# Moving the second layer's residual projection from the vector engine to the scalar engine, with its bias deferred to the output stage

A Trainium2 kernel in raw Bass, reviewed for correctness before it was run.

## The reference

~~~python
import numpy as np
import jax
import jax.numpy as jnp
def _softmax(x, axis=-1):
    return jax.nn.softmax(x, axis=axis)
def _gelu(x):
    return jax.nn.gelu(x, approximate=True)
def _silu(x):
    return jax.nn.silu(x)
def _sigmoid(x):
    return jax.nn.sigmoid(x)
def _layernorm(x, axis=-1, eps=1e-05):
    m = jnp.mean(x, axis=axis, keepdims=True)
    v = jnp.var(x, axis=axis, keepdims=True)
    return (x - m) / jnp.sqrt(v + eps)
def _scatter_add(tgt, idx, src, axis=0):
    return tgt.at[idx].add(src)
def _segment_sum(src, seg, n):
    return jax.ops.segment_sum(src, seg, n)
kernel_name = 'mk_gnn_resnorm_d2_gnn_r8_275127'
def setup_inputs(seed: int=0):
    np.random.seed(seed)
    _w = jnp.asarray
    def _rec_inputs():
        import jax
        import jax.numpy as jnp
        _gk = jax.random.key(seed)
        x = -0.0005121 + 1.001 * jax.random.normal(jax.random.fold_in(_gk, 1), (12500, 32), jnp.float32)
        src = jax.random.randint(jax.random.fold_in(_gk, 2), (200000,), 0, 12500, jnp.int32)
        dst = jnp.minimum((12500 * jax.random.uniform(jax.random.fold_in(_gk, 3), (200000,)) ** 2.0).astype(jnp.int32), 99999)
        _o = jnp.argsort(dst, stable=True)
        src = src[_o]
        dst = dst[_o]
        edge_attr3_2x32 = -8.16379e-05 + 0.999858 * jax.random.normal(jax.random.fold_in(_gk, 12), (200000, 2, 32), jnp.float32)
        return (x, src, dst, edge_attr3_2x32)
    x, src, dst, edge_attr3_2x32 = _rec_inputs()
    def _L0_gnn_setup():
        import jax, jax.numpy as jnp
        import numpy as np
        N_NODES = 12500
        N_EDGES = 200000
        D_IN, D_HID, D_OUT = (32, 64, 32)
        def sage_conv(x, edge_index, W_l, b_l, W_r, num_segments):
            src, dst = (edge_index[0], edge_index[1])
            agg = jax.ops.segment_sum(x[src], dst, num_segments=num_segments)
            return agg @ W_l.T + b_l + x @ W_r.T
        key = jax.random.key(seed)
        ks = jax.random.split(key, 8)
        x = jax.random.normal(ks[0], (N_NODES, D_IN), dtype=jnp.float32)
        edge_index = jax.random.randint(ks[1], (2, N_EDGES), 0, N_NODES, dtype=jnp.int64)
        s_in = 1.0 / np.sqrt(D_IN)
        s_hid = 1.0 / np.sqrt(D_HID)
        W_l_in = jax.random.normal(ks[2], (D_HID, D_IN), dtype=jnp.float32) * s_in
        b_l_in = jnp.zeros((D_HID,), dtype=jnp.float32)
        W_r_in = jax.random.normal(ks[3], (D_HID, D_IN), dtype=jnp.float32) * s_in
        W_l_out = jax.random.normal(ks[4], (D_OUT, D_HID), dtype=jnp.float32) * s_hid
        b_l_out = jnp.zeros((D_OUT,), dtype=jnp.float32)
        W_r_out = jax.random.normal(ks[5], (D_OUT, D_HID), dtype=jnp.float32) * s_hid
        return {'x': x, 'edge_index': edge_index, 'W_l_in': W_l_in, 'b_l_in': b_l_in, 'W_r_in': W_r_in, 'W_l_out': W_l_out, 'b_l_out': b_l_out, 'W_r_out': W_r_out}
    _L0_gnn_all = _L0_gnn_setup()
    _L0_gnn_in = {k: v for k, v in _L0_gnn_all.items() if k in ('W_l_in', 'b_l_in', 'W_r_in', 'W_l_out', 'b_l_out', 'W_r_out')}
    del _L0_gnn_all
    def _L1_gnn_setup():
        import jax, jax.numpy as jnp
        import numpy as np
        N = 6250
        E = 200000
        H = 2
        F = 32
        IN = 32
        OUT = 32
        NEG_SLOPE = 0.2
        key = jax.random.key(seed)
        ks = jax.random.split(key, 11)
        s = 0.1
        return {'feat': jax.random.normal(ks[0], (N, IN), jnp.float32), 'r_feat': jax.random.normal(ks[1], (E, H, F), jnp.float32), 'src': jax.random.randint(ks[2], (E,), 0, N), 'dst': jax.random.randint(ks[3], (E,), 0, N), 'W1': jax.random.normal(ks[4], (IN, OUT), jnp.float32) * s, 'b1': jnp.zeros((OUT,), jnp.float32), 'W2s': jax.random.normal(ks[5], (IN, H * F), jnp.float32) * s, 'b2s': jnp.zeros((H * F,), jnp.float32), 'W2d': jax.random.normal(ks[6], (IN, H * F), jnp.float32) * s, 'b2d': jnp.zeros((H * F,), jnp.float32), 'attn': jax.random.normal(ks[7], (1, H, F), jnp.float32) * s}
    _L1_gnn_all = _L1_gnn_setup()
    _L1_gnn_in = {k: v for k, v in _L1_gnn_all.items() if k in ('W1', 'b1', 'W2s', 'b2s', 'W2d', 'b2d', 'attn')}
    del _L1_gnn_all
    return {'x': x, 'src': src, 'dst': dst, 'edge_attr3_2x32': edge_attr3_2x32, 'L0_gnn_W_l_in': _L0_gnn_in['W_l_in'], 'L0_gnn_b_l_in': _L0_gnn_in['b_l_in'], 'L0_gnn_W_r_in': _L0_gnn_in['W_r_in'], 'L0_gnn_W_l_out': _L0_gnn_in['W_l_out'], 'L0_gnn_b_l_out': _L0_gnn_in['b_l_out'], 'L0_gnn_W_r_out': _L0_gnn_in['W_r_out'], 'L1_gnn_W1': _L1_gnn_in['W1'], 'L1_gnn_b1': _L1_gnn_in['b1'], 'L1_gnn_W2s': _L1_gnn_in['W2s'], 'L1_gnn_b2s': _L1_gnn_in['b2s'], 'L1_gnn_W2d': _L1_gnn_in['W2d'], 'L1_gnn_b2d': _L1_gnn_in['b2d'], 'L1_gnn_attn': _L1_gnn_in['attn']}
def reference(x, src, dst, edge_attr3_2x32, L0_gnn_W_l_in, L0_gnn_b_l_in, L0_gnn_W_r_in, L0_gnn_W_l_out, L0_gnn_b_l_out, L0_gnn_W_r_out, L1_gnn_W1, L1_gnn_b1, L1_gnn_W2s, L1_gnn_b2s, L1_gnn_W2d, L1_gnn_b2d, L1_gnn_attn):
    import jax
    import jax.numpy as jnp
    def _L0_gnn_ref(x, edge_index, W_l_in, b_l_in, W_r_in, W_l_out, b_l_out, W_r_out):
        import jax, jax.numpy as jnp
        import numpy as np
        N_NODES = 12500
        N_EDGES = 200000
        D_IN, D_HID, D_OUT = (32, 64, 32)
        def sage_conv(x, edge_index, W_l, b_l, W_r, num_segments):
            src, dst = (edge_index[0], edge_index[1])
            agg = jax.ops.segment_sum(x[src], dst, num_segments=num_segments)
            return agg @ W_l.T + b_l + x @ W_r.T
        n = x.shape[0]
        h = sage_conv(x, edge_index, W_l_in, b_l_in, W_r_in, n)
        h = jax.nn.relu(h)
        out = sage_conv(h, edge_index, W_l_out, b_l_out, W_r_out, n)
        return out
    def _L1_gnn_ref(feat, r_feat, src, dst, W1, b1, W2s, b2s, W2d, b2d, attn):
        import jax, jax.numpy as jnp
        import numpy as np
        N = 6250
        E = 200000
        H = 2
        F = 32
        IN = 32
        OUT = 32
        NEG_SLOPE = 0.2
        n = feat.shape[0]
        feat_src = (feat @ W2s + b2s).reshape(n, H, F)
        feat_dst = (feat @ W2d + b2d).reshape(n, H, F)
        en = feat_src[src]
        ev = feat_dst[dst]
        e = jax.nn.leaky_relu(en + ev, negative_slope=NEG_SLOPE)
        e = jnp.sum(e * attn, axis=-1, keepdims=True)
        m = jax.ops.segment_max(e, dst, num_segments=n)
        m = jnp.where(jnp.isfinite(m), m, 0.0)
        ee = jnp.exp(e - m[dst])
        denom = jax.ops.segment_sum(ee, dst, num_segments=n)
        alpha = ee / jnp.maximum(denom[dst], 1e-09)
        msg = jax.nn.softmax(en * r_feat * alpha, axis=-1)
        g_agg = jax.ops.segment_sum(msg, dst, num_segments=n)
        g_sum = jnp.sum(g_agg, axis=1)
        rst = (feat + g_sum) @ W1 + b1
        return rst
    edge_index = jnp.stack([src, dst])
    x = _layernorm(x + _L0_gnn_ref(x, edge_index, L0_gnn_W_l_in, L0_gnn_b_l_in, L0_gnn_W_r_in, L0_gnn_W_l_out, L0_gnn_b_l_out, L0_gnn_W_r_out), axis=-1)
    x = _layernorm(x + _L1_gnn_ref(x, edge_attr3_2x32, src, dst, L1_gnn_W1, L1_gnn_b1, L1_gnn_W2s, L1_gnn_b2s, L1_gnn_W2d, L1_gnn_b2d, L1_gnn_attn), axis=-1)
    return x
_drawn_inputs = setup_inputs
def setup_inputs(seed=0):
    import zlib
    import numpy as np
    out = dict(_drawn_inputs(seed))
    spreads = {'L0_gnn_b_l_in': (0.0, 0.296),
     'L0_gnn_b_l_out': (0.0, 0.8),
     'L1_gnn_b1': (0.0, 0.1),
     'L1_gnn_b2s': (0.0, 0.8),
     'L1_gnn_b2d': (0.0, 0.8)}
    factors = {'edge_attr3_2x32': 8.0, 'L1_gnn_W2s': 8.0, 'L1_gnn_W2d': 8.0, 'L1_gnn_attn': 8.0}
    for name, (base, spread) in spreads.items():
        noise = np.random.default_rng([zlib.crc32(name.encode()), seed]).standard_normal(out[name].shape)
        drawn = base * np.exp(spread * noise) if base else spread * noise
        out[name] = jnp.asarray(drawn.astype(out[name].dtype))
    for name, factor in factors.items():
        out[name] = (out[name] * factor).astype(out[name].dtype)
    return out
~~~

## The kernel before

This version passed the check below.

Parts that the change does not touch are left out, as marked.

~~~python
import concourse.bass as bass
from concourse import mybir
from concourse.alu_op_type import AluOpType as ALU
from contextlib import ExitStack
F32 = mybir.dt.float32
I32 = mybir.dt.int32
BF16 = mybir.dt.bfloat16
F16 = mybir.dt.float16
ACT = mybir.ActivationFunctionType
AX = mybir.AxisListType
DVE_ENGINE = [mybir.EngineType.DVE]
SP_ENGINE = [mybir.EngineType.SP]
P = 128
HEAD = 4
K = 4
GROUP = P * K
WINDOW = 128
SLOTS = 4
SG = 2
ST = SG * K
IG = SLOTS * SG
F = 32
HID = 64
H = 2
ROW = HID + H
PART = 7
BEFORE = 3
SROWS = 64
BIG = 1.0e38
EPS = 1e-5
SLOPE = 0.2
SCRATCH = 16432
CLAMPED = "set-up clamps the starts"
NOWHERE = 1 << 20
CLASSES = ((2, 64, 64), (3, 84, 42), (4, 64, 32), (5, 72, 24), (6, 63, 21), (7, 72, 18), (8, 80, 16), (9, 84, 14),
           (10, 96, 12), (11, 66, 11), (12, 50, 10), (13, 99, 9), (14, 18, 9), (14, 48, 8), (15, 64, 8))
FIRST_TILES = 912
HEAD_TILES = sum(tiles for _, tiles, _ in CLASSES)
WIDEST = max(span for span, _, _ in CLASSES)
ALL_HIGHS = 100
BANK = 512
RING = 4
LEAD = 2
QUARTERS = 4
# ... lines 45 to 145 left out
def build(nc, x, src, dst, edge_attr, wl_in, bl_in, wr_in, wl_out, bl_out, wr_out,
          w1, b1, w2s, b2s, w2d, b2d, attn, out):
    N, E = x.shape[0], src.shape[0]
    IT, G, J, NCH = sizes(N, E)
    LONG = K * GROUP
    NK = NCH * K
    assert NK == ALL_HIGHS
    FULLJ, RESTJ = E // LONG, E % LONG
    assert J <= P and RESTJ % K == 0 and N % K == 0
    y_dram = nc.dram_tensor("y_scratch", (NCH * GROUP, F), F32, kind="Internal").ap()
    fs_dram = nc.dram_tensor("fs_scratch", (NCH * GROUP, ROW), F32, kind="Internal").ap()
    fd_dram = nc.dram_tensor("fd_scratch", (NCH * GROUP, ROW), F32, kind="Internal").ap()
    en_dram = nc.dram_tensor("en_scratch", (IT * SLOTS, P, ST * ROW), F32, kind="Internal").ap()
    dst_dram = nc.dram_tensor("dst_scratch", ((BEFORE + G + SROWS + 1) * GROUP,), I32, kind="Internal").ap()
    dcol_dram = nc.dram_tensor("dst_columns", (P, G * K), F32, kind="Internal").ap()
    drow_dram = nc.dram_tensor("dst_rows", (J, LONG), F32, kind="Internal").ap()
    rel_dram = nc.dram_tensor("rel_scratch", (IT * SLOTS + 2, ST * P), F16, kind="Internal").ap()
    e_dram = nc.dram_tensor("scores_scratch", (G * GROUP, H), F32, kind="Internal").ap()
    nd_dram = nc.dram_tensor("stats_scratch", (NCH * GROUP, 2 * H), F32, kind="Internal").ap()
    with ExitStack() as whole:
        def sb(name, shape, dt=F32, ctx=whole):
            return ctx.enter_context(nc.sbuf_tensor(name, shape, dt))
        by_slot = {stage: [whole.enter_context(nc.semaphore(f"{stage}_gathered{s}")) for s in range(SLOTS)]
                   for stage in ("sum_x", "sum_y", "scores")}
        alone = {stage: whole.enter_context(nc.semaphore(f"{stage}_gathered"))
                 for stage in ("all_x", "all_y", "scores", "messages")}
        spent = []
        def new_sem(ctx, name):
            sem = ctx.enter_context(nc.semaphore(name))
# ... lines 175 to 177 left out
            with nc.Block() as block:
                @block.vector
                def _(dve):
                    dve.sem_clear(range(min(spent), max(spent) + 1))
            spent.clear()
        ident = sb("ident", [P, P])
        iota = sb("iota", [P, WINDOW])
        unit_col = sb("unit_col", [P, 1])
        pid = sb("pid", [P, 1])
        ones = sb("ones", [1, P])
        attn_sb = sb("attn_sb", [P, HID])
        w_in_t = sb("w_in_t", [4 * F, HID])
        wr_back = sb("wr_back", [F, HID])
        b_out = sb("b_out", [P, 1])
        b_in = sb("b_in", [HID, 1])
        w_out_t = sb("w_out_t", [HID, F])
        w_node = sb("w_node", [F + 1, 2 * ROW + F])
        w1_twice = sb("w1_twice", [HID, F])
        table_a = sb("table_a", [P, NCH * GROUP])
        scratch = sb("scratch", [P, SCRATCH])
        nodes = sb("nodes", [P, NCH, K, F])
        rest = sb("rest", [P, NCH, K, F])
        src_idx = sb("src_idx", [P, G + IG, K], I32)
        dst_rel = sb("dst_rel", [P, G + SG, K])
        e_tab = sb("e_tab", [P, BEFORE + G + SROWS, K, H])
        win = sb("win", [1, G], I32)
        head = Head()
        HB, T1 = len(head.blocks), HEAD_TILES
        JH = -(-T1 // 16)
        assert T1 % ST == 0 and NK * 5 <= 512
        HT = JH * 16
        COUNTS = NK * P
        count_dram = nc.dram_tensor("count_scratch", (head.first_blocks, P, NK * P), BF16, kind="Internal").ap()
        head_win = sb("head_win", [1, HB], I32)
        head_rel = sb("head_rel", [P, HB])
        at = COUNTS
        head_key, at = scratch[:, at:at + HT], at + HT
# ... lines 215 to 219 left out
        assert at <= SCRATCH
        flat_rest = rest[:, :, :, :].rearrange("p c k f -> p (c k) f")
        general = sb("general", [1, 1], I32)
        attn_whole = sb("attn_whole", [P, HID])
# ... lines 224 to 227 left out
        BIG_W = 2 * F + 2 * ROW
        w_big, add_big = (nodes[:, :, :, :].rearrange("p c k f -> p (c k f)")[:, i * BIG_W:(i + 1) * BIG_W]
                          for i in range(2))
        with ExitStack() as ctx:
# ... lines 232 to 254 left out
            ps_t = ctx.enter_context(nc.psum_tensor("ps_t", [P, 16, P], F32))
            ps_w = ctx.enter_context(nc.psum_tensor("ps_w", [P, 4, 128], F32))
            ps_b = ctx.enter_context(nc.psum_tensor("ps_b", [P, 512], F32))
            ps_s = ctx.enter_context(nc.psum_tensor("ps_starts", [P, 2, 512], F32))
            CLASS_COLUMNS = len(CLASSES) * P
# ... lines 260 to 305 left out
            def _(pool):
                pool.iota(iota_i[:, :], [[1, P]], base=0, channel_multiplier=0).then_inc(iotas, 1)
                pool.iota(pid_i[:, :], [[0, 1]], base=0, channel_multiplier=1).then_inc(iotas, 1)
                pool.memset(nodes[:, N // GROUP:NCH, :, :], 0.0).then_inc(pads_set, 1)
                pool.memset(w_node[:, :], 0.0).then_inc(pads_set, 1)
                pool.memset(lead[:, :], -1).then_inc(around_set, 1)
                pool.memset(trail[:, :], NOWHERE).then_inc(around_set, 1)
                pool.memset(table_a[0:3 * F, 2 * CLASS_COLUMNS:], 0.0)
                pool.memset(column_i[:, :], 0).then_inc(pads_set, 1)
                pool.iota(count_i, [[1, WIDEST * NK]], base=0, channel_multiplier=0).then_inc(within_made, 1)
                pool.memset(spread_i, 1).then_inc(within_made, 1)
# ... lines 317 to 326 left out
            def _(sp):
# ... lines 328 to 334 left out
                sp.dma_start(after_i[0:FULLJ, :], dst[LONG:E:LONG].rearrange("(j a) -> j a", a=1),
                             allow_slow_non_contiguous=True).then_inc(after_loaded, 16)
                sp.wait_ge(pads_set, 2)
                full = N // GROUP
                sp.dma_start(nodes[:, 0:full, :, :].rearrange("p c k f -> p c (k f)"),
# ... lines 340 to 360 left out
            def _(act):
# ... lines 362 to 367 left out
                act.dma_start(attn_sb[:, :], attn.rearrange("a h f -> a (h f)").to_broadcast([P, HID])).then_inc(w_loaded, 16)
                act.wait_ge(pads_set, 2)
                act.dma_start(w_node[0:F, 0:HID], w2s).then_inc(w_loaded, 16)
                act.dma_start(w_node[0:F, ROW:ROW + HID], w2d).then_inc(w_loaded, 16)
# ... lines 372 to 377 left out
                tile, b = 0, 0
                act.wait_ge(pads_set, 3)
                for span, tiles, per_block in CLASSES:
                    blocks = tiles // per_block
# ... lines 382 to 388 left out
            def _(dve):
# ... lines 390 to 407 left out
                dve.tensor_copy(src_idx[:, 0:G, :].rearrange("p (j c) k -> p j (c k)", c=K),
                                ps_t[:, :, 0:J].rearrange("p a j -> p j a")).then_inc(turned_used, 1)
                dve.memset(src_idx[:, G:G + IG, :], 0)
                dve.wait_ge(turned, 2)
# ... lines 412 to 417 left out
                dve.tensor_copy(src_v[:, :].rearrange("p (j c) -> p j c", c=16),
                                ps_t[:, :, 0:JH].rearrange("p a j -> p j a")).then_inc(head_used, 1)
                dve.wait_ge(head_used, 1)
                link(dve.tensor_scalar(low_i[:, :], src_v[:, :], 2, P - 1, ALU.logical_shift_right, ALU.bitwise_and))
# ... lines 422 to 539 left out
            def _(pe):
# ... lines 541 to 583 left out
                pe.wait_ge(win_ready, 1)
                pe.matmul(ps_b[:, 0:G], ones[0:1, :], win_f[0:1, :], start=True, stop=True).then_inc(win_spread, 1)
                pe.wait_ge(bad_ready, 1)
                pe.transpose(ps_b[0:1, 0:P], bad[:, 3:4], ident[:, :]).then_inc(bad_turned, 1)
        TURN = 150
        def segment_sum_pass(tag, table_dram, values, carry, plan, store):
# ... lines 590 to 596 left out
            with ExitStack() as ctx:
# ... lines 598 to 600 left out
                ps_c = [ctx.enter_context(nc.psum_tensor(f"{tag}_ps_c{i}", [P, 2, 512], F32)) for i in range(3)]
                ps_d = ctx.enter_context(nc.psum_tensor(f"{tag}_ps_d", [P, 512], F32))
                ps_s = ctx.enter_context(nc.psum_tensor(f"{tag}_ps_s", [P, 512], F32))
# ... lines 604 to 651 left out
                def _(act):
                    for i in range(lent):
# ... lines 654 to 661 left out
                        act.activation(onehot[:, i % 2, :, :], onehot[:, i % 2, :, :], ACT.Relu,
                                       bias=unit_col[:, 0:1], scale=-2.0).then_inc(lent_ready, 1)
                    if values is not None:
                        act.activation(parts[:, :, 0:F], values, ACT.Copy).then_inc(cut, 1)
                    for u, unit in enumerate(head.units[plan.first_unit:plan.end_unit]):
                        b, q, d = unit["block"], unit["size"], unit["span"]
                        if values is not None and u in (4, 8):
                            act.wait_ge(less, u // 4)
                            part = u // 4
                            act.activation(parts[:, :, part * F:(part + 1) * F], carry, ACT.Copy).then_inc(cut, 1)
                        c, odd = divmod(u - TURN, 2)
                        if values is not None and 0 <= c < NCH and not odd:
# ... lines 674 to 691 left out
                        act.activation(to, ps_c[u % 3][:, :, 0:q].rearrange("p h (d a) -> p h a d", d=d),
                                       ACT.Copy).then_inc(kept, 1)
                @block.tensor
                def _(pe):
# ... lines 696 to 833 left out
        NS = IT * SLOTS
        general_e = e_tab[:, BEFORE:BEFORE + G, :, :]
        NB = NK
        SLOT = SG * GROUP
# ... lines 838 to 843 left out
        def general_sum(tag, rows, table, slots, fill, cleared):
            with ExitStack() as ctx:
                rel = sb(f"{tag}_rel", [P, ST], F32, ctx)
                ps = ctx.enter_context(nc.psum_tensor(f"{tag}_ps", [rows, WINDOW], F32))
# ... lines 848 to 907 left out
        def slot_columns(table, n):
            return table[:, bass.ds(n * SG, SG), :].rearrange("p g k -> p (g k)")
        def gathering(tag, table_dram, width):
            gathered = alone[tag]
            def fill(ctx, asked):
# ... lines 913 to 1125 left out
        with ExitStack() as ctx:
# ... lines 1127 to 1136 left out
            SPAN = 4
            spans = [slice(c, min(c + SPAN, NCH)) for c in range(0, NCH, SPAN)]
            ps_h = [ctx.enter_context(nc.psum_tensor(f"ps_h{i}", [P, GROUP], F32)) for i in range(2)]
            ps_t = [ctx.enter_context(nc.psum_tensor(f"ps_t{i}", [P, GROUP], F32)) for i in range(2)]
            ps_y = ctx.enter_context(nc.psum_tensor("ps_y", [P, K, SPAN, F], F32))
            ps_b = [ctx.enter_context(nc.psum_tensor(f"ps_b{i}", [P, 512], F32)) for i in range(3)]
# ... lines 1143 to 1151 left out
            def _(pe):
# ... lines 1153 to 1159 left out
                def layer_out(g):
# ... lines 1161 to 1164 left out
                    for i, c in enumerate(range(chunks.start, chunks.stop)):
                        m = pe.matmul(ps_t[g % 2][i * F:(i + 1) * F, :], w_out_t[:, :],
                                      table_a[0:HID, c * GROUP:(c + 1) * GROUP], start=True, stop=True)
                    m.then_inc(t_summed, 1)
                def turn_back(g):
                    width = (spans[g].stop - spans[g].start) * F
                    pe.wait_ge(t_ready, g + 1)
                    if g:
                        pe.wait_ge(y_used, g)
                    for k in range(K):
                        m = pe.transpose(ps_y[:, k, 0:width // F, :].rearrange("p c f -> p (c f)"),
                                         turned_y[0:width, g % 2, k:GROUP:K], ident[0:width, 0:width])
                    m.then_inc(y_summed, 1)
                for g, chunks in enumerate(spans):
                    for c in range(chunks.start, chunks.stop):
                        layer_in(c)
                    if g == 1:
                        pe.wait_ge(columns_made, 1)
                        pe.matmul(ps_b[0][0:F, 0:BIG_W], centre, columns[0:F, :], start=True, stop=True)\
                          .then_inc(centred_out, 1)
                        for part in (2, 3):
                            pe.matmul(ps_b[1][part * F:(part + 1) * F, 0:BIG_W], centre, columns[0:F, :],
                                      start=True, stop=True)
                        pe.matmul(ps_b[2][:, 0:BIG_W], last_row, columns, start=True, stop=True)
                    if g == 2:
                        pe.wait_ge(centred_in, 1)
                        pe.matmul(ps_b[1][0:HID, 0:BIG_W], wr_back[:, :], centred, start=True, stop=True)\
                          .then_inc(big_out, 1)
                    if g:
                        layer_out(g - 1)
                    if g >= 2:
                        turn_back(g - 2)
                layer_out(len(spans) - 1)
                turn_back(len(spans) - 2)
                turn_back(len(spans) - 1)
            @block.scalar
            def _(act):
                def cut_part(g, part):
                    rows = chunk_rows(g)
                    if part:
                        act.wait_ge(less, g * 2 + part)
                    else:
                        act.wait_ge(y_used, g + 1)
                    act.activation(parts[:, rows, part * F:(part + 1) * F], (left if part else y_sb)[:, rows, :], ACT.Copy)\
                       .then_inc(cut, 1)
                for c in range(NCH):
                    act.wait_ge(h_summed, c + 1)
                    half = c % 2
                    act.activation(table_a[0:HID, c * GROUP:(c + 1) * GROUP],
                                   ps_h[c // 2 % 2][half * HID:(half + 1) * HID, :], ACT.Relu,
                                   bias=b_in[:, 0:1]).then_inc(h_ready, 1)
                    g, i = divmod(c, SPAN)
                    if g >= 3 and i < 3:
# ... lines 1218 to 1224 left out
            def _(dve):
# ... lines 1226 to 1230 left out
                def take_turned(g):
                    width = (spans[g].stop - spans[g].start) * F
                    dve.wait_ge(t_summed, g + 1)
                    if g >= 2:
                        dve.wait_ge(y_summed, g - 1)
                    dve.tensor_copy(turned_y[0:width, g % 2, :], ps_t[g % 2][0:width, :]).then_inc(t_ready, 1)
                def take_rows(g):
                    chunks = spans[g].stop - spans[g].start
# ... lines 1239 to 1241 left out
                def add_bias(c):
                    x_t = table_a[3 * F:4 * F, c * GROUP:(c + 1) * GROUP]
                    dve.wait_ge(h_summed, c + 1)
                    dve.tensor_scalar(x_t, x_t, b_out[3 * F:4 * F, 0:1], None, ALU.add)
                dve.memset(last_row[0:F, :], 0.0)
                dve.memset(last_row[F:F + 1, :], 1.0)
                dve.tensor_scalar(centre, ident[0:F, 0:F], 1.0 / F, None, ALU.subtract)
                dve.tensor_copy(columns[0:F, 0:F], ident[0:F, 0:F])
                dve.memset(columns[F:F + 1, 0:F], 0.0)
                dve.tensor_tensor(columns[0:F, F:2 * F], w_node[0:F, 2 * ROW:2 * ROW + F], ident[0:F, 0:F], ALU.add)
                dve.tensor_copy(columns[F:F + 1, F:2 * F], w_node[F:F + 1, 2 * ROW:2 * ROW + F]).then_inc(rows_made, 1)
                dve.tensor_reduce(row_mean[:, 1:2], w1_twice[:, :], AX.X, ALU.add)
                dve.wait_ge(rows_made, 1)
                dve.tensor_reduce(row_mean[0:F + 1, 0:1], columns[:, F:2 * F], AX.X, ALU.add).then_inc(means_summed, 1)
                dve.wait_ge(means_summed, 1)
                dve.tensor_scalar(row_mean[:, 1:2], row_mean[:, 1:2], 1.0 / F, None, ALU.mult)
                dve.tensor_scalar(row_mean[0:F + 1, 0:1], row_mean[0:F + 1, 0:1], 1.0 / F, None, ALU.mult)\
                   .then_inc(means_scaled, 1)
                dve.wait_ge(means_scaled, 1)
                dve.tensor_scalar(w1_twice[:, :], w1_twice[:, :], row_mean[:, 1:2], None, ALU.subtract)
                dve.tensor_scalar(columns[:, F:2 * F], columns[:, F:2 * F], row_mean[0:F + 1, 0:1], None, ALU.subtract)\
                   .then_inc(levelled, 1)
                dve.wait_ge(levelled, 1)
                dve.tensor_copy(columns[:, 2 * F:], w_node[:, 0:2 * ROW]).then_inc(columns_made, 1)
                for g, chunks in enumerate(spans):
                    for c in range(chunks.start, chunks.stop):
                        add_bias(c)
                    if g == 2:
                        dve.wait_ge(centred_out, 1)
                        dve.tensor_copy(centred, ps_b[0][0:F, 0:BIG_W]).then_inc(centred_in, 1)
                    if g == 3:
                        dve.wait_ge(big_out, 1)
                        dve.tensor_copy(w_big[:, :], ps_b[1][:, 0:BIG_W])
                        dve.tensor_copy(add_big[:, :], ps_b[2][:, 0:BIG_W])
                    if g:
                        take_turned(g - 1)
                    if g >= 2:
                        take_rows(g - 2)
                    if g >= 3:
                        for part in range(2):
                            take_off(g - 3, part)
                n = len(spans)
                take_turned(n - 1)
                take_rows(n - 2)
                take_rows(n - 1)
                for g in range(n - 3, n):
                    for part in range(2):
                        take_off(g, part)
            @block.gpsimd
            def _(pool):
                for c in range(NCH):
                    pool.wait_ge(h_summed, c + 1)
                    pool.memset(table_a[2 * F:3 * F, c * GROUP:(c + 1) * GROUP], 0.0)
# ... lines 1295 to 1297 left out
                    sp.wait_ge(y_used, g + 1)
                    sp.dma_start(y_dram[chunks.start * GROUP:chunks.stop * GROUP, :]
                                 .rearrange("(c p k) f -> p c (k f)", p=P, k=K),
                                 y_sb[:, chunk_rows(g), :].rearrange("p (c k) f -> p c (k f)", k=K))\
                      .then_inc(y_stored, 16)
                sp.wait_ge(y_stored, 16 * len(spans))
        segment_sum_pass("sum_y", y_dram, None, None, Plan(head, head.first_blocks, HB), False)
        general_sum("all_y", F, table_a[2 * F:3 * F, :], E, gathering("all_y", y_dram, F), F)
        early.close()
        reset_semaphores()
        with ExitStack() as ctx:
            BUFS = 4
            var = sb("var", [P, NK], F32, ctx)
            squares = sb("squares", [P, 2, K, F], F32, ctx)
            fsd = sb("fsd", [P, BUFS, 2, K, ROW], F32, ctx)
            ps = [ctx.enter_context(nc.psum_tensor(f"ps_n{i}", [P, K, 256], F32)) for i in range(4)]
            sem = lambda n: new_sem(ctx, f"n1_{n}")
            (pads_set, rows_loaded, places_made, places_stored, projected, squared, var_ready, sqrt_done, rec_done,
             taken) = map(sem, ("pads_set", "rows_loaded", "places_made", "places_stored", "projected", "squared",
                                "var_ready", "sqrt_done", "rec_done", "taken"))
            stored = [sem(f"stored{i}") for i in range(BUFS)]
            dst_rows = scratch[0:J + 1, 0:LONG]
            firsts = scratch[0:J + 1, LONG:LONG + K]
            placed = scratch[0:J + 1, LONG + K:LONG + K + LONG // 2].bitcast(F16)
            full = J // 32 * 32
            assert full < J < P and LONG == 2 * ST * P
            block = ctx.enter_context(nc.Block())
            @block.tensor
            def _(pe):
                for c in range(NCH):
                    if c >= 4:
                        pe.wait_ge(taken, c - 3)
                    for k in range(K):
                        m = pe.matmul(ps[c % 4][:, k, 0:BIG_W], table_a[:, c * GROUP + k:(c + 1) * GROUP:K], w_big[:, :],
                                      start=True, stop=True)
                    m.then_inc(projected, 1)
            @block.scalar
            def _(act):
                def root(c):
                    act.wait_ge(var_ready, c + 1)
                    act.activation(var[:, c * K:(c + 1) * K], var[:, c * K:(c + 1) * K], ACT.Sqrt).then_inc(sqrt_done, 1)
                for c in range(NCH):
                    act.wait_ge(projected, c + 1)
                    for k in range(K):
                        a = act.activation(squares[:, c % 2, k, :], ps[c % 4][:, k, 0:F], ACT.Square,
                                           accum_out=var[:, c * K + k:c * K + k + 1])
                    a.then_inc(squared, 1)
                    if c:
                        root(c - 1)
                root(NCH - 1)
            @block.vector
            def _(dve):
                def finish(c):
                    dve.wait_ge(sqrt_done, c + 1)
                    dve.reciprocal(var[:, c * K:(c + 1) * K], var[:, c * K:(c + 1) * K]).then_inc(rec_done, 1)
                    dve.wait_ge(rec_done, c + 1)
                    if c >= BUFS:
                        dve.wait_ge(stored[c % BUFS], c // BUFS * 32)
                    for k in range(K):
                        by = var[:, c * K + k:c * K + k + 1]
                        dve.scalar_tensor_tensor(rest[:, c, k, :], ps[c % 4][:, k, F:2 * F], by, add_big[:, F:2 * F],
                                                 ALU.mult, ALU.add)
                        t = dve.scalar_tensor_tensor(fsd[:, c % BUFS, :, k, :], ps[c % 4][:, k, 2 * F:BIG_W]
                                                     .rearrange("p (w f) -> p w f", w=2), by,
                                                     add_big[:, 2 * F:].rearrange("p (w f) -> p w f", w=2),
                                                     ALU.mult, ALU.add)
                    t.then_inc(taken, 1)
                for c in range(NCH):
                    dve.wait_ge(squared, c + 1)
                    dve.tensor_scalar(var[:, c * K:(c + 1) * K], var[:, c * K:(c + 1) * K], 1.0 / F, EPS, ALU.mult,
                                      ALU.add).then_inc(var_ready, 1)
                    if c:
                        finish(c - 1)
                finish(NCH - 1)
            @block.gpsimd
            def _(pool):
                pool.memset(scratch[full:P, 0:LONG], float(NOWHERE)).then_inc(pads_set, 1)
                pool.wait_ge(rows_loaded, 32)
                pool.tensor_scalar(firsts, dst_rows[:, 0:LONG:GROUP], float(N), None, ALU.min)\
                    .then_inc(places_made, 1)
                pool.wait_ge(places_made, 1)
                pool.tensor_tensor(dst_rows.rearrange("j (c q) -> j c q", c=K),
                                   dst_rows.rearrange("j (c q) -> j c q", c=K),
                                   wide(firsts, 2, [J + 1, K, GROUP]), ALU.subtract).then_inc(places_made, 1)
                pool.wait_ge(places_made, 2)
                for c in range(K):
                    pool.tensor_scalar(placed[:, c * GROUP:(c + 1) * GROUP].rearrange("j (k p) -> j k p", k=K),
                                       dst_rows[:, c * GROUP:(c + 1) * GROUP].rearrange("j (p k) -> j k p", k=K),
                                       float(2 * WINDOW), -1.0, ALU.min, ALU.max).then_inc(places_made, 1)
                pool.memset(e_tab[:, :, :, :], 0.0)
                for c in range(NCH):
                    pool.wait_ge(projected, c + 1)
                    pool.memset(table_a[0:HID, c * GROUP:(c + 1) * GROUP], 0.0)
            @block.sync
            def _(sp):
                sp.wait_ge(pads_set, 1)
                sp.dma_start(dst_rows[0:full, :], drow_dram[0:full, :]).then_inc(rows_loaded, 16)
                sp.dma_start(dst_rows[full:J, :], drow_dram[full:J, :]).then_inc(rows_loaded, 16)
                for c in range(NCH):
                    if c == 6:
                        sp.wait_ge(places_made, 2 + K)
                        rows = rel_dram.rearrange("(j a) q -> j (a q)", a=2)
                        sp.dma_start(rows[0:full, :], placed[0:full, :]).then_inc(places_stored, 16)
                        sp.dma_start(rows[full:J + 1, :], placed[full:J + 1, :]).then_inc(places_stored, 16)
                    sp.wait_ge(taken, c + 1)
                    for which, table in enumerate((fs_dram, fd_dram)):
                        sp.dma_start(table[c * GROUP:(c + 1) * GROUP, :].rearrange("(p k) f -> p (k f)", k=K),
                                     fsd[:, c % BUFS, which, :, :].rearrange("p k f -> p (k f)")).then_inc(stored[c % BUFS], 16)
                sp.wait_ge(places_stored, 32)
                for i in range(BUFS):
                    sp.wait_ge(stored[i], (NCH + BUFS - 1 - i) // BUFS * 32)
        LAG = (PART + 1) * SLOTS + 1
        TAIL = NS - LAG
        assert PART * IG + BEFORE <= SROWS and IT > PART + 3
        with ExitStack() as ctx:
# ... lines 1413 to 1445 left out
            FIRST, LAST, SAME, JOIN, NEXT, BOTH, BOTHN, NBOTH, NBOTHN, NJOIN, NNEXT, VALUE, STATE = range(13)
            saved = sb("saved", [1, 2, H], F32, ctx)
            cin = sb("cin", [1, P], F32, ctx)
            ps_e = [[ctx.enter_context(nc.psum_tensor(f"ps_e{i}{g}", [P, K, P], F32)) for g in range(SG)]
# ... lines 1450 to 1452 left out
            ps_m = [ctx.enter_context(nc.psum_tensor(f"ps_m{i}", [HID, 512], F32)) for i in range(2)]
            ps_s = ctx.enter_context(nc.psum_tensor("ps_s", [P, K, P], F32))
            ps_r = ctx.enter_context(nc.psum_tensor("ps_r", [P, 512], F32))
# ... lines 1456 to 1521 left out
            def _(sp):
                AHEAD = LAG - 1
# ... lines 1524 to 1589 left out
            def _(pool):
# ... lines 1591 to 1602 left out
                def heads(q):
                    return en[:, q, :, 0:HID].rearrange("p t (h f) -> p t h f", h=H)
                def each(columns):
                    return wide(columns.rearrange("p (t h) -> p t h", h=H), 3, [P, ST, H, F])
                def step(m, n, q, piece):
                    if exists(n, 0):
                        pool.wait_ge(top_ready, n + 1)
                        pool.tensor_tensor(heads(q), heads(q), each(bias[:, q, :]), ALU.subtract).then_inc(centred, 1)
                        pool.wait_ge(centred, n - (TAIL - 1))
                        pool.tensor_tensor(heads(q), heads(q),
# ... lines 1613 to 1680 left out
            def _(act):
                def make_onehot(to, n):
# ... lines 1683 to 1686 left out
                    act.wait_ge(distant, n + 1)
                    act.activation(to, to, ACT.Relu, bias=unit_col[:, 0:1], scale=-2.0).then_inc(oh_msg_ready, 1)
                def step(m, n, s, piece):
                    if exists(n, 1):
# ... lines 1691 to 1920 left out
        with ExitStack() as ctx:
            SPAN = 4
            spans = [slice(c, min(c + SPAN, NCH)) for c in range(0, NCH, SPAN)]
            var = sb("var2", [P, NK], F32, ctx)
            work = scratch[:, 0:NK * F].rearrange("p (a f) -> p a f", f=F)
            turned_out = scratch[:, NK * F:NK * F + 2 * GROUP].rearrange("p (w q) -> p w q", w=2)
            ps_t = [ctx.enter_context(nc.psum_tensor(f"ps_out_t{i}", [P, GROUP], F32)) for i in range(2)]
            ps = [ctx.enter_context(nc.psum_tensor(f"ps_out{i}", [P, K, SPAN, F], F32)) for i in range(2)]
            sem = lambda n: new_sem(ctx, f"o_{n}")
            projected, copied, turned, taken_in, squared, summed, var_ready, sqrt_done, rec_ready, out_ready, stored = \
                map(sem, ("projected", "copied", "turned", "taken_in", "squared", "summed", "var_ready", "sqrt_done",
                          "rec_ready", "out_ready", "stored"))
            def chunk_rows(g):
# ... lines 1934 to 1936 left out
            def _(pe):
                def turn_back(g):
                    width = (spans[g].stop - spans[g].start) * F
                    pe.wait_ge(copied, g + 1)
                    if g >= 2:
                        pe.wait_ge(taken_in, g - 1)
                    for k in range(K):
                        m = pe.transpose(ps[g % 2][:, k, 0:width // F, :].rearrange("p c f -> p (c f)"),
                                         turned_out[0:width, g % 2, k:GROUP:K], ident[0:width, 0:width])
                    m.then_inc(turned, 1)
                for g, chunks in enumerate(spans):
                    if g >= 2:
                        pe.wait_ge(copied, g - 1)
                    for i, c in enumerate(range(chunks.start, chunks.stop)):
                        m = pe.matmul(ps_t[g % 2][i * F:(i + 1) * F, :], w1_twice[:, :],
                                      table_a[0:HID, c * GROUP:(c + 1) * GROUP], start=True, stop=True)
                    m.then_inc(projected, 1)
                    if g:
                        turn_back(g - 1)
                turn_back(len(spans) - 1)
            @block.scalar
            def _(act):
                def take(g):
                    width = (spans[g].stop - spans[g].start) * F
                    act.wait_ge(projected, g + 1)
                    if g >= 2:
                        act.wait_ge(turned, g - 1)
                    act.activation(turned_out[0:width, g % 2, :], ps_t[g % 2][0:width, :], ACT.Copy).then_inc(copied, 1)
                def square(g):
                    rows = chunk_rows(g)
                    act.wait_ge(taken_in, g + 1)
                    act.activation(work[:, rows, :], flat_rest[:, rows, :], ACT.Square).then_inc(squared, 1)
                def root(g):
                    act.wait_ge(var_ready, g + 1)
                    act.activation(var[:, chunk_rows(g)], var[:, chunk_rows(g)], ACT.Sqrt).then_inc(sqrt_done, 1)
                for g in range(len(spans) + 2):
                    if g < len(spans):
                        take(g)
                    if 1 <= g <= len(spans):
                        square(g - 1)
                    if g >= 2:
                        root(g - 2)
            @block.vector
            def _(dve):
                def add(g):
                    rows, chunks = chunk_rows(g), spans[g].stop - spans[g].start
                    part = flat_rest[:, rows, :].rearrange("p (c k) f -> p c k f", k=K)
                    dve.wait_ge(turned, g + 1)
                    dve.tensor_tensor(part, part, ps[g % 2][:, :, 0:chunks, :].rearrange("p k c f -> p c k f"), ALU.add)\
                       .then_inc(taken_in, 1)
                def variance(g):
                    rows = chunk_rows(g)
                    dve.wait_ge(squared, g + 1)
                    dve.tensor_reduce(var[:, rows], work[:, rows, :], AX.X, ALU.add).then_inc(summed, 1)
                    dve.wait_ge(summed, g + 1)
                    dve.tensor_scalar(var[:, rows], var[:, rows], 1.0 / F, EPS, ALU.mult, ALU.add).then_inc(var_ready, 1)
                def reciprocal(g):
                    rows = chunk_rows(g)
                    dve.wait_ge(sqrt_done, g + 1)
                    dve.reciprocal(var[:, rows], var[:, rows]).then_inc(rec_ready, 1)
                for g in range(len(spans) + 2):
                    if g < len(spans):
# ... lines 1999 to 2025 left out
_INS = ["x", "src", "dst", "edge_attr3_2x32", "L0_gnn_W_l_in", "L0_gnn_b_l_in", "L0_gnn_W_r_in", "L0_gnn_W_l_out",
        "L0_gnn_b_l_out", "L0_gnn_W_r_out", "L1_gnn_W1", "L1_gnn_b1", "L1_gnn_W2s", "L1_gnn_b2s", "L1_gnn_W2d",
        "L1_gnn_b2d", "L1_gnn_attn"]
def kernel(**inputs):
# ... lines 2030 to 2034 left out
    for name in _INS:
        a = np.ascontiguousarray(inputs[name])
        arrays[f"in_{name}"] = a
        args.append(nc.dram_tensor(f"in_{name}", a.shape, mybir.dt.from_np(a.dtype), kind="ExternalInput").ap())
    out = nc.dram_tensor("out", arrays["in_x"].shape, F32, kind="ExternalOutput").ap()
# ... lines 2040 to 2042 left out
~~~

## The change

In the first normalisation stage the vector engine evacuated both the residual projection `rest` and the two score tables from PSUM. The change moves the `rest` part to the scalar engine as a copy scaled per partition by the reciprocal deviation, two chunks behind the squares, which shortens the vector engine's work per chunk. That copy cannot add a bias which varies along the free dimension. The centred bias is therefore laid out once as a per-partition column `b_last` by four small matmuls, and added in the last stage, where features lie on partitions, while `ps_t` is evacuated.

~~~diff
--- before.py
+++ after.py
@@ -192,8 +192,9 @@
         b_in = sb("b_in", [HID, 1])
         w_out_t = sb("w_out_t", [HID, F])
         w_node = sb("w_node", [F + 1, 2 * ROW + F])
         w1_twice = sb("w1_twice", [HID, F])
+        b_last = sb("b_last", [P, 1])
         table_a = sb("table_a", [P, NCH * GROUP])
         scratch = sb("scratch", [P, SCRATCH])
         nodes = sb("nodes", [P, NCH, K, F])
         rest = sb("rest", [P, NCH, K, F])
@@ -1185,8 +1186,11 @@
                         for part in (2, 3):
                             pe.matmul(ps_b[1][part * F:(part + 1) * F, 0:BIG_W], centre, columns[0:F, :],
                                       start=True, stop=True)
                         pe.matmul(ps_b[2][:, 0:BIG_W], last_row, columns, start=True, stop=True)
+                        for part in range(P // F):
+                            pe.matmul(ps_b[2][part * F:(part + 1) * F, BIG_W:BIG_W + 1], columns[F:F + 1, F:2 * F],
+                                      last_row[F:F + 1, 0:1], start=True, stop=True)
                     if g == 2:
                         pe.wait_ge(centred_in, 1)
                         pe.matmul(ps_b[1][0:HID, 0:BIG_W], wr_back[:, :], centred, start=True, stop=True)\
                           .then_inc(big_out, 1)
@@ -1272,8 +1276,9 @@
                     if g == 3:
                         dve.wait_ge(big_out, 1)
                         dve.tensor_copy(w_big[:, :], ps_b[1][:, 0:BIG_W])
                         dve.tensor_copy(add_big[:, :], ps_b[2][:, 0:BIG_W])
+                        dve.tensor_copy(b_last[:, :], ps_b[2][:, BIG_W:BIG_W + 1])
                     if g:
                         take_turned(g - 1)
                     if g >= 2:
                         take_rows(g - 2)
@@ -1312,10 +1317,10 @@
             fsd = sb("fsd", [P, BUFS, 2, K, ROW], F32, ctx)
             ps = [ctx.enter_context(nc.psum_tensor(f"ps_n{i}", [P, K, 256], F32)) for i in range(4)]
             sem = lambda n: new_sem(ctx, f"n1_{n}")
             (pads_set, rows_loaded, places_made, places_stored, projected, squared, var_ready, sqrt_done, rec_done,
-             taken) = map(sem, ("pads_set", "rows_loaded", "places_made", "places_stored", "projected", "squared",
-                                "var_ready", "sqrt_done", "rec_done", "taken"))
+             taken, rest_taken) = map(sem, ("pads_set", "rows_loaded", "places_made", "places_stored", "projected", "squared",
+                                "var_ready", "sqrt_done", "rec_done", "taken", "rest_taken"))
             stored = [sem(f"stored{i}") for i in range(BUFS)]
             dst_rows = scratch[0:J + 1, 0:LONG]
             firsts = scratch[0:J + 1, LONG:LONG + K]
             placed = scratch[0:J + 1, LONG + K:LONG + K + LONG // 2].bitcast(F16)
@@ -1326,8 +1331,9 @@
             def _(pe):
                 for c in range(NCH):
                     if c >= 4:
                         pe.wait_ge(taken, c - 3)
+                        pe.wait_ge(rest_taken, c - 3)
                     for k in range(K):
                         m = pe.matmul(ps[c % 4][:, k, 0:BIG_W], table_a[:, c * GROUP + k:(c + 1) * GROUP:K], w_big[:, :],
                                       start=True, stop=True)
                     m.then_inc(projected, 1)
@@ -1335,17 +1341,27 @@
             def _(act):
                 def root(c):
                     act.wait_ge(var_ready, c + 1)
                     act.activation(var[:, c * K:(c + 1) * K], var[:, c * K:(c + 1) * K], ACT.Sqrt).then_inc(sqrt_done, 1)
+                def keep_rest(c):
+                    act.wait_ge(rec_done, c + 1)
+                    for k in range(K):
+                        a = act.activation(rest[:, c, k, :], ps[c % 4][:, k, F:2 * F], ACT.Copy,
+                                           scale=var[:, c * K + k:c * K + k + 1])
+                    a.then_inc(rest_taken, 1)
                 for c in range(NCH):
                     act.wait_ge(projected, c + 1)
                     for k in range(K):
                         a = act.activation(squares[:, c % 2, k, :], ps[c % 4][:, k, 0:F], ACT.Square,
                                            accum_out=var[:, c * K + k:c * K + k + 1])
                     a.then_inc(squared, 1)
                     if c:
                         root(c - 1)
+                    if c >= 2:
+                        keep_rest(c - 2)
                 root(NCH - 1)
+                keep_rest(NCH - 2)
+                keep_rest(NCH - 1)
             @block.vector
             def _(dve):
                 def finish(c):
                     dve.wait_ge(sqrt_done, c + 1)
@@ -1354,10 +1370,8 @@
                     if c >= BUFS:
                         dve.wait_ge(stored[c % BUFS], c // BUFS * 32)
                     for k in range(K):
                         by = var[:, c * K + k:c * K + k + 1]
-                        dve.scalar_tensor_tensor(rest[:, c, k, :], ps[c % 4][:, k, F:2 * F], by, add_big[:, F:2 * F],
-                                                 ALU.mult, ALU.add)
                         t = dve.scalar_tensor_tensor(fsd[:, c % BUFS, :, k, :], ps[c % 4][:, k, 2 * F:BIG_W]
                                                      .rearrange("p (w f) -> p w f", w=2), by,
                                                      add_big[:, 2 * F:].rearrange("p (w f) -> p w f", w=2),
                                                      ALU.mult, ALU.add)
@@ -1960,9 +1974,10 @@
                     width = (spans[g].stop - spans[g].start) * F
                     act.wait_ge(projected, g + 1)
                     if g >= 2:
                         act.wait_ge(turned, g - 1)
-                    act.activation(turned_out[0:width, g % 2, :], ps_t[g % 2][0:width, :], ACT.Copy).then_inc(copied, 1)
+                    act.activation(turned_out[0:width, g % 2, :], ps_t[g % 2][0:width, :], ACT.Identity,
+                                   bias=b_last[0:width, 0:1]).then_inc(copied, 1)
                 def square(g):
                     rows = chunk_rows(g)
                     act.wait_ge(taken_in, g + 1)
                     act.activation(work[:, rows, :], flat_rest[:, rows, :], ACT.Square).then_inc(squared, 1)
~~~

## The check

The check is the build for the chip, then a run in the instruction-level simulator with its race detector on. The run must end, and the outputs must be finite and agree with the reference within bounds. The ways it can end:

A. it passes
B. a data race: two accesses to the same memory (SBUF, PSUM or DRAM) that nothing orders, a PSUM bank conflict among them
C. a semaphore race: a wait that different increments can meet, or an increment or clear that is not ordered with a wait and can change what the wait sees
D. deadlock or hang: instructions wait on each other for ever, whether the build finds the cycle, the simulator stops, or the run times out
E. NaN or inf turns up in an output or on the way
F. wrong values: finite, but they differ from the reference by more than the check allows
G. a read of memory that was never written or still holds another tile's data, or an access out of bounds
H. the build refuses the kernel: no space, an operand or instruction that the hardware rules do not allow, or a check of the builder such as low-precision accumulation
I. the chip stops the program with an error

## The review, before the run

**Shared PSUM banks in the n1 stage (least trust).** `keep_rest(c)` reads `ps[c % 4][:, k, F:2 * F]` on ACT. `finish(c)` reads `ps[c % 4][:, k, 2 * F:BIG_W]` on DVE. Both start from the same event, `rec_done >= c + 1`, and nothing orders one against the other.
- Each `ps` tensor is [P, 4, 256] fp32, so two k share a bank, and both engines touch all four quadrants.
- The bytes are disjoint and both accesses are reads, so this is no ordinary data race.
- The Trainium skill's PSUM page says that two engines on one bank and quadrant collide on silicon, reads against reads included. A detector that applies that rule to every pair would object.
- By program order ACT does `squares(c)` and `root(c-1)` before `keep_rest(c-2)`, so DVE is usually finished by then. In the tail, `keep_rest(NCH - 1)` can come close to DVE's last chunk. A `taken` wait would have closed this.
- A detector of conflicting writes has nothing to report.

**PE reuse of `ps`.** Chunk c overwrites the buffer of c-4 after `taken >= c-3` and `rest_taken >= c-3`. Both mean that c-4 is finished, and the squares of c-4 precede them through `squared`, `var_ready` and `sqrt_done`. Safe.

**Deadlock.** ACT trip c needs `projected >= c+1`.
- That needs `rest_taken >= c-3`. `keep_rest(c-3)` ran in trip c-1, so the count is already c-2.
- `keep_rest(c-2)` needs `rec_done >= c-1`, from `finish(c-2)`. Its inputs are `squared >= c` and `root(c-2)`, both from ACT trip c-1.
- The tail runs `root(24)` before `keep_rest(23)` and `keep_rest(24)`, so `finish(24)` is released.
- The `stored` waits depend on SP and Pool, neither of which waits on `rest_taken`. No cycle.

**Semaphore counts.** `rest_taken` receives 25 increments from one engine, and PE waits up to 21. The last four have no waiter, but the block's end orders them, as it already does for Pool's last unsignalled `memset` of `table_a`. `rec_done` gains a second waiter but no second incrementer.

**`var`.** ACT reads column c as `scale` only after the reciprocal has signalled. No later instruction writes that column.

**The four new matmuls.** lhsT is `columns[F:F + 1, F:2 * F]`, [1, 32]. rhs is `last_row[F:F + 1, 0:1]`, [1, 1]. Both start at partition 32. The outputs are [32, 1] at partitions 0, 32, 64 and 96, column 196 of a 512-column bank.
- `start=True` clears written-bits, not data, so columns 0:196 survive. The n1 stage already packs two such matmuls per bank.
- `columns_made` orders the operands. `big_out` is incremented by a later PE matmul, so DVE's copy into `b_last` is ordered.

**Bias layout.** `b_last[i*32+f]` is `columns[F, F+f]`, the centred b1. In the output stage `ps_t` holds chunk i, feature f at partition `i * F + f`, so `bias=b_last[0:width, 0:1]` matches. The last of seven spans has one chunk, width 32, all initialised. The bias is added once per node: it left `rest` and entered `turned_out`, which `add(g)` adds before the variance. `b_last` lives in `whole`, with block boundaries between writer and reader.

**Build.** `ACT.Copy` now takes a [P, 1] scale, and `ACT.Identity` a [P, 1] bias. Both forms are ordinary activation operands. PSUM use is unchanged. SBUF grows by one [P, 1] column. The hidden scores stage could be tight, but the visible long-lived tensors come to roughly 175 KB per partition, so this is unlikely to matter.

**Numerics.** Only the order of one fp32 addition changes. Padded rows get a finite scale because of EPS.

Chances: A 0.56, B 0.30, C 0.02, D 0.02, E 0.01, F 0.02, G 0.01, H 0.05, I 0.01.

Forecast: A.

## The result

The version failed with a data race.

~~~text
PsumBankConflict: PSUM bank conflict (core 0): Activation READ(ps_n0) and the earlier DVE READ(ps_n0) both use PSUM bank 0, partitions 0-31, and nothing orders them: the earlier instruction is DVE instruction #3062 and engine Activation is only synchronized with DVE instructions through #3060. Two engines may not access one 2048-byte PSUM bank within the same 32-partition quadrant at the same time, reads included and whether or not their bytes overlap (here partitions 0-127 on DVE and 0-127 on Activation): the bank is one single-ported RAM per partition and the hardware does not arbitrate. On trn2 the NEFF runs to completion and NRT reports TRAINIUM_NC_ERROR_TYPE_PSUM_COLLISION (NRT_EXEC_COMPLETED_WITH_ERR, code 1004), a colliding read can return corrupted data and a colliding Activation or DVE write is mostly dropped; measured for every pairing of a PE write, an Activation read or write and a DVE read or write in one block, clean across quadrants and across banks. Order the two with a semaphore wait, or put them on different banks. (neuron-cc's scheduler fences such pairs, in a pass concourse does not run; Tile serializes the accesses to each PSUM bank.)
Prior Instruction I-40800 : DVE TensorScalarPtr out=[dt.float32@fsd_set+66:[[2112, 128], [264, 2], [1, 66]]] in=[dt.float32@ps_n0_set+320:[[1024, 128], [1, 132]], dt.float32@var_set+1:[[100, 128], [1, 1]], dt.float32@nodes_set+260:[[3200, 128], [1, 132]]] op0=AluOpType.mult reverse0=False op1=AluOpType.add reverse1=False apply_transpose=False is_tensor_scalar_addr=False is_scalar_tensor_tensor=True is_tensor_tensor_scan=False negate_second_output=False 
Current Instruction I-40510 : ACT Activation wait:S[n1_rec_done]>=1 out=[dt.float32@rest_set:[[3200, 128], [1, 32]]] in=[dt.float32@ps_n0_set+32:[[1024, 128], [1, 32]], 0, dt.float32@var_set:[[100, 128], [1, 1]], 0] func=ActivationFunctionType.Copy 
~~~

## The repair

A later version passed the same check. Against the failing version:

~~~diff
--- before.py
+++ after.py
@@ -1337,19 +1337,19 @@
                         m = pe.matmul(ps[c % 4][:, k, 0:BIG_W], table_a[:, c * GROUP + k:(c + 1) * GROUP:K], w_big[:, :],
                                       start=True, stop=True)
                     m.then_inc(projected, 1)
             @block.scalar
             def _(act):
                 def root(c):
                     act.wait_ge(var_ready, c + 1)
                     act.activation(var[:, c * K:(c + 1) * K], var[:, c * K:(c + 1) * K], ACT.Sqrt).then_inc(sqrt_done, 1)
                 def keep_rest(c):
-                    act.wait_ge(rec_done, c + 1)
+                    act.wait_ge(taken, c + 1)
                     for k in range(K):
                         a = act.activation(rest[:, c, k, :], ps[c % 4][:, k, F:2 * F], ACT.Copy,
                                            scale=var[:, c * K + k:c * K + k + 1])
                     a.then_inc(rest_taken, 1)
                 for c in range(NCH):
                     act.wait_ge(projected, c + 1)
                     for k in range(K):
                         a = act.activation(squares[:, c % 2, k, :], ps[c % 4][:, k, 0:F], ACT.Square,
                                            accum_out=var[:, c * K + k:c * K + k + 1])
~~~

## Why

**The fault.** The change moves the read of columns `F:2 * F` of `ps[c % 4]` from the vector engine to the scalar engine. It orders that read only by `act.wait_ge(rec_done, c + 1)`. `rec_done` is raised by `dve.reciprocal(...)`, which stands in `finish(c)` before the four `scalar_tensor_tensor` instructions that read columns `2 * F:BIG_W` of the same `ps[c % 4]`. So one increment releases both readers, and nothing orders them against each other. Before the change both reads were on DVE, in one queue.

**The banks.** `ps_n{i}` is `[P, K, 256]` in fp32, so one k takes 1024 bytes, and k = 0 and k = 1 share a 2048-byte bank. Columns 32:64 and 64:196 are disjoint bytes of one bank, on all 128 partitions.

**The tool's message, by its operands.**
- The ACT instruction waits for `n1_rec_done` >= 1. It reads `ps_n0` from 32, with its scale at `var` offset 0. That is `keep_rest(0)`, k = 0.
- The DVE instruction reads `ps_n0` from 320 = 256 + 64, with its scalar at `var` + 1 and its output at `fsd` + 66. That is `finish(0)`, k = 1.
- ACT is synchronized with DVE "only" through #3060 and the conflict is #3062. This fits the reciprocal being #3060 and k = 0 being #3061.

**No other path orders them.**
- `finish(0)` runs in DVE trip 1, and `keep_rest(0)` runs in ACT trip 2.
- Earlier in ACT trip 2, `root(1)` waits for `var_ready` >= 2. DVE posts that in trip 1 before it enters `finish(0)`.
- `projected` >= 3 adds nothing, because PE waits on `taken` only from c = 4.
- In later trips PE chunk c has waited for `taken` >= c - 3, which covers `finish(c - 4)`. `keep_rest(c - 2)` would need `finish(c - 2)`. By this count every chunk has the same gap; the tool printed only c = 0.

**The repair.** One line changes: `keep_rest` now has `act.wait_ge(taken, c + 1)`. `taken` is raised by the k = 3 `scalar_tensor_tensor` of `finish(c)`, the last DVE read of that buffer for chunk c. ACT therefore reads the banks only after DVE has left them. `finish(c)` itself waits for `rec_done` >= c + 1 before those reads, so the scale in `var` stays ordered.

This cures the fault, since it adds the missing order in hardware terms and hides nothing from the checker. It closes no cycle: `taken` for c - 2 needs `root(c - 2)`, which ACT issued one trip earlier, and the repaired version ran to the end.

**Lines that had no part in it.** The four matmuls into `ps_b[2]`, the copy into `b_last`, the extra PE wait on `rest_taken`, and the `ACT.Identity` with a bias in the output stage stay as they were. The repaired version passes with all of them.

**Not settled.** Nothing shows whether the two reads overlap in time in the failing version, or what the later ACT start costs. The four `ps` tensors fill all 16 KiB of PSUM per partition, so separate banks would need a new layout (not run).

## On a chip

Yes, whenever the two reads overlap in time: by the Trainium skill's PSUM page, a ScalarE read beside a VectorE read on one bank and quadrant raised the collision error on every measured run, and colliding reads mostly got wrong data. Wrong elements could then land in `rest` or in the score tables. Whether this kernel's timing makes them overlap is not shown.

## The review in hindsight

The review named the exact place and gave the later repair ("A `taken` wait would have closed this"), but it put 0.30 on B and forecast A. The step that went wrong is the weighing of two sentences: "A detector that applies that rule to every pair would object" and "A detector of conflicting writes has nothing to report." The forecast leaned on the second, unchecked. The check is stated with its race detector on, and its data-race case names a PSUM bank conflict expressly. The review had itself just cited the rule that reads against reads collide.

The step before it leaned on timing: "DVE is usually finished by then". That is no ordering. ACT's `root(c-1)` waits for a `var_ready` that DVE posts before it enters `finish(c-2)`, so the program order cited there gives no edge past the reciprocal. The concern about the tail was also too narrow, since the report came at c = 0. Two readers of one bank released by the same increment should have decided the forecast.

## What to carry to other kernels

When part of a PSUM evacuation moves to a second engine, order the two engines by bank and 32-partition quadrant, not by byte: two reads of disjoint columns still conflict. Make the second engine wait on the semaphore of the first engine's last access to that bank, not on the event that released the first engine. Check also that whoever next writes the bank waits for the second engine, as PE does here with `rest_taken`. Count which instruction raises the semaphore and which accesses stand behind it; "usually finished by then" is not an order, and the message here reports that nothing orders the two accesses, not that they were seen to overlap in time.
